# A change to a kernel

A Trainium2 kernel in raw Bass. Each change is traced through the code before it is run; then its result is given, and at the end why.

## The inputs

From the reference program:

~~~python
kernel_name = 'mk_conv_seq_d2_conv_nhwc64_f43b41'
~~~

The reference program's inputs, by name, type and shape:

~~~text
x: float32 [8, 64, 64, 64]
L0_conv_wf: float32 [64, 8]
L0_conv_bf: float32 [8]
L0_conv_wg: float32 [64, 8]
L0_conv_bg: float32 [8]
L0_conv_wh: float32 [64, 64]
L0_conv_bh: float32 [64]
L0_conv_gamma: float32 []
L1_conv_Wq: float32 [64, 64]
L1_conv_bq: float32 [64]
L1_conv_Wk: float32 [64, 64]
L1_conv_bk: float32 [64]
L1_conv_Wv: float32 [64, 64]
L1_conv_bv: float32 [64]
L1_conv_gamma: float32 [1]
~~~

## The kernel

This version passes the check below. Parts that the changes do not touch are left out, as marked.

~~~python
from contextlib import ExitStack
import concourse.bass as bass
from concourse import mybir
F32 = mybir.dt.float32
F16 = mybir.dt.float16
BF16 = mybir.dt.bfloat16
I32 = mybir.dt.int32
ALU = mybir.AluOpType
ACT = mybir.ActivationFunctionType
AX_X = mybir.AxisListType.X
ds = bass.ds
P = 128
BANK = 512
EXPONENT_BITS = 0x7F800000
HALF_TOP = 14
def attention_pair_kernel(nc, x, wf, bf, wg, bg, wh, bh, gamma0, wq, bq, wk, bk, wv, bv, gamma1, out):
    B, H, W, C = x.shape
    N = H * W
    CK = wf.shape[1]
    T = N // P
    C1 = C + 1
    NQ = N // BANK
    CH = 2 * BANK
    NCH = N // CH
    BPC = CH // P
    KS = 9 * CK
    KM = KS + 3
    MROW = 64
    GFW = 2 * CK
    PW = GFW + C
    TR = BANK // P
    RND = T // TR
    RT = T // BPC
    ATN = N // BANK
    ATS = T * ATN
    U0 = 8
    U1 = 2 * NCH
# ... lines 38 to 41 left out
    FREE = 1
    EARLY = U0 // 4
    LAST = T - U0
    MROW_AT = LAST + 2
    TURN_AT = LAG0 + 1
    SUMS = 4
    SQ = CH // SUMS
    GROUP = 4
    ADDS = T // GROUP * (GROUP - 1) - 1
    TILES = BPC * ATN
# ... lines 52 to 55 left out
    with ExitStack() as ctx:
        def sb(name, shape, dt):
            return ctx.enter_context(nc.sbuf_tensor(name, shape, dt))
        def sem(name):
            return ctx.enter_context(nc.semaphore(name))
        score_banks = ctx.enter_context(nc.psum_tensor("score_banks", [P, 4, BANK], F32))
        sum_banks = ctx.enter_context(nc.psum_tensor("sum_banks", [P, 4, BANK], F32))
        x_in = sb("x_in", [P, T + BPC, C], F32)
        x_mid = sb("x_mid", [P, T, C], F32)
        x_tr = sb("x_tr", [C1, N], F32)
        w0 = sb("w0", [C1, PW], F32)
        w1 = sb("w1", [C1, 2, C], F32)
        w1s = sb("w1s", [C1, 2 * C], F32)
        w1v = sb("w1v", [C1, C], F32)
        w_row = sb("w_row", [C1, 1], F32)
        x_abs = sb("x_abs", [C1, 1], F32)
        bound_in = sb("bound_in", [C1, 1], F32)
        gammas = sb("gammas", [P, 2], F32)
        ident = sb("ident", [P, P], F32)
        ident_b = sb("ident_b", [P, P], BF16)
        ones = sb("ones", [C1, 1], F32)
# ... lines 77 to 94 left out
        att0 = sb("att0", [P, BPC, C], F32)
        e_whole = sb("e_whole", [P, U1, CH], F32)
        o_tr = sb("o_tr", [P, NCH, BANK], F32)
        q_split = sb("q_split", [P, N], F16)
        k_high = sb("k_high", [P, N], F16)
        k_low = sb("k_low", [P, N], F16)
        v1 = sb("v1", [P, T, C], F32)
        v_scaled = sb("v_scaled", [P, 2, NCH, C], F32)
        no_bias = sb("no_bias", [P, 1], F32)
        bound = sb("bound", [P, 1], F32)
        pow2 = sb("pow2", [P, 1], F32)
        inv_pow2 = sb("inv_pow2", [P, 1], F32)
        up = sb("up", [P, 1], F32)
        down1 = sb("down1", [P, 1], F32)
        down = sb("down", [P, 1], F32)
        neg_down = sb("neg_down", [P, 1], F32)
        chunk_max = sb("chunk_max", [P, 2, NCH], F32)
        exp_bias = sb("exp_bias", [P, U1], F32)
        row_max1 = sb("row_max1", [P, 2], F32)
        below_max = sb("below_max", [P, 2, NCH], F32)
        chunk_w = sb("chunk_w", [P, 2, NCH], F32)
        part_sum = sb("part_sum", [P, 2, NCH], F32)
        part_scr = sb("part_scr", [P, NCH], F32)
        row_sum1 = sb("row_sum1", [P, 2], F32)
        inv_sum1 = sb("inv_sum1", [P, 2], F32)
        norm_w = sb("norm_w", [P, 2, NCH], F32)
        w_in, x_loaded, y_stored = sem("w_in"), sem("x_loaded"), sem("y_stored")
        ident_zero, ident_f, ident_ready, const_ready = sem("ident_zero"), sem("ident_f"), sem("ident_ready"), sem("const_ready")
# ... lines 123 to 128 left out
        max_split, mrow_ps, mrow_sb = sem("max_split"), sem("mrow_ps"), sem("mrow_sb")
        st_ready, exp0_done, pv0_done = sem("st_ready"), sem("exp0_done"), sem("pv0_done")
        att0_ready, x_mid_ready = sem("att0_ready"), sem("x_mid_ready")
        bound_sent, bound_ps, w1s_ready = sem("bound_sent"), sem("bound_ps"), sem("w1s_ready")
        v1_ps, v1_sb = sem("v1_ps"), sem("v1_sb")
        qk_ps, high_done, low_done = sem("qk_ps"), sem("high_done"), sem("low_done")
        k_copied = [sem(f"k_copied_{j}") for j in range(NCH)]
        s_ready, bias_ready, exp1_done, pv1_done = sem("s_ready"), sem("bias_ready"), sem("exp1_done"), sem("pv1_done")
        below_ready, chunk_w_ready, y_ready = sem("below_ready"), sem("chunk_w_ready"), sem("y_ready")
        dve_step = sem("dve_step")
        v0_copied, d0_copied, turned0 = sem("v0_copied"), sem("d0_copied"), sem("turned0")
        e_added = sem("e_added")
        v_scaled_ready = sem("v_scaled_ready")
        o_act, o_dve, o_ps = sem("o_act"), sem("o_dve"), sem("o_ps")
        block = ctx.enter_context(nc.Block())
        N_W = 14
        def wait_x_tr(eng, image, layer, r=RT - 1):
            eng.wait_ge(xt_act[layer], image * RT + r + 1)
            eng.wait_ge(xt_dve[layer], image * RT + r + 1)
        def loads(image, early=False):
            return image + 1 if early else image * 2
        g_cols = g_tr[:, :, :].rearrange("k a n -> k (a n)")
        g_blocks = g_stack[:, :, :, :].rearrange("p a t c -> p (a t) c")
        def on_pool(i):
            return i % GROUP != GROUP - 1
        def adds_with(i):
            return max((GROUP - 1) * (i // GROUP) + i % GROUP, 1)
        def half_of_blocks(r, odd):
            return x_tr[0:C, r * CH:(r + 1) * CH].rearrange("c (k a n) -> c k a n", a=2, n=P)[:, :, odd, :]
        def half_of_chunk(slot, odd):
            return e_whole[:, slot, :].rearrange("p (k a n) -> p k a n", a=2, n=P)[:, :, odd, :]
        @block.sync
        def _(sp):
            def load(image, first_block):
                sp.dma_start(x_in[:, first_block:first_block + T, :], x_t[image]).then_inc(x_loaded, 16)
            for col, w_, b_ in ((0, wg, bg), (CK, wf, bf), (GFW, wh, bh)):
                n = w_.shape[1]
                sp.dma_start(w0[0:C, col:col + n], w_).then_inc(w_in, 16)
                sp.dma_start(w0[C:C1, col:col + n], b_.unsqueeze(0)).then_inc(w_in, 16)
            load(0, 0)
            for k, w_, b_ in ((0, wq, bq), (1, wk, bk)):
                sp.dma_start(w1[0:C, k, :], w_).then_inc(w_in, 16)
                sp.dma_start(w1[C:C1, k, :], b_.unsqueeze(0)).then_inc(w_in, 16)
            sp.dma_start(w1v[0:C, :], wv).then_inc(w_in, 16)
            sp.dma_start(w1v[C:C1, :], bv.unsqueeze(0)).then_inc(w_in, 16)
            sp.dma_start(gammas[:, 0:1], gamma0.partition_broadcast(P)).then_inc(w_in, 16)
            sp.dma_start(gammas[:, 1:2], gamma1.partition_broadcast(P)).then_inc(w_in, 16)
            sp.wait_ge(xt_ps[0], RT)
            load(1 % B, 0)
            sp.wait_ge(xt_ps[0], 2 * RT)
            load(0, BPC)
            with sp.Fori(0, B) as image:
                ahead, following = (image + 2) % B, (image + 1) % B
                sp.wait_ge(x_mid_ready, image * NCH + NCH - 1 + FREE)
                load(ahead, 0)
                sp.wait_ge(xt_ps[1], (image + 1) * RT)
                load(following, BPC)
                for j in range(NCH):
                    cols = slice(j * CH, (j + 1) * CH)
                    for part, done in ((k_high, high_done), (k_low, low_done)):
                        sp.wait_ge(done, 2 * (image * NQ + (j + 1) * (CH // BANK)))
                        sp.dma_start(part[0:C, cols], part[C:P, cols]).then_inc(k_copied[j], 16)
                for j in range(NCH):
                    sp.wait_ge(y_ready, image * NCH + j + 1 + FREE)
                    sp.dma_start(out_t[image, :, j * BPC:(j + 1) * BPC, :],
                                 x_mid[:, j * BPC:(j + 1) * BPC, :]).then_inc(y_stored, 16)
            sp.wait_ge(x_loaded, (3 + 2 * B) * 16)
            sp.wait_ge(y_stored, 16 * (NCH * B + FREE))
        @block.gpsimd
        def _(pool):
            nc.gpsimd.memset(ident[:], 0.0).then_inc(ident_zero, 1)
            pool.wait_ge(ident_zero, 1)
            nc.gpsimd.affine_select(out=ident[:], in_=ident[:], compare_op=ALU.not_equal, fill=1.0, base=0,
                                    pattern=[[-1, P]], channel_multiplier=1).then_inc(ident_f, 1)
# ... lines 203 to 213 left out
            nc.gpsimd.memset(credit[:, 4:5], 0.0).then_inc(pv1_done, FREE_E1)
            nc.gpsimd.memset(no_bias[:], 0.0).then_inc(const_ready, 1)
            for n, (free, by) in enumerate(((y_ready, FREE), (att0_ready, FREE), (x_mid_ready, FREE), (y_stored, 16 * FREE))):
                nc.gpsimd.memset(credit[:, 8 + n:9 + n], 0.0).then_inc(free, by)
            nc.gpsimd.memset(zeros[:], 0.0).then_inc(const_ready, 1)
            pool.wait_ge(const_ready, 9)
            def stack_g(image, par):
                for k in range(3):
                    pool.wait_ge(piece_ready, image * 3 + k + 1)
                    dst = g_stack[:, par, :, 3 * CK * k:3 * CK * (k + 1)].rearrange("p t (r c) -> p t r c", r=3)
                    src = piece[k][:, :, 0:CK].unsqueeze(2).to_broadcast([P, T, 3, CK])
                    one = ones_b[:, :].unsqueeze(2).unsqueeze(3).to_broadcast([P, T, 3, CK])
                    nc.gpsimd.tensor_tensor(dst, src, one, ALU.mult).then_inc(g_stacked, 1)
            def add_probs(image, q, i):
                step = image * NCH * T + q * T + i
# ... lines 229 to 238 left out
            def residual(image, q):
                pool.wait_ge(x_loaded, 16 * (2 * image + 3))
                pool.wait_ge(y_stored, (image * NCH + FREE) * 16)
                pool.wait_ge(att0_ready, image * NCH + q + 1 + FREE)
                nc.gpsimd.tensor_tensor(x_mid[:, q * BPC:(q + 1) * BPC, :], att0[:, :, :],
                                        x_in[:, (q + 1) * BPC:(q + 2) * BPC, :], ALU.add).then_inc(x_mid_ready, 1)
# ... lines 245 to 257 left out
        def _(pe):
# ... lines 259 to 268 left out
            def project0(image, par, early):
                pe.wait_ge(x_loaded, 16 * loads(image, early))
                transposes(image, 0, x_in)
                for r in range(RND):
                    if r < RT:
                        wait_x_tr(pe, image, 0, r)
                    if r >= 4:
                        pe.wait_ge(pj_act if r % 2 == 0 else pj_dve, image * (RND // 2) + (r - 4) // 2 + 1)
                    for k in range(TR):
                        t = r * TR + k
                        mm = nc.tensor.matmul(score_banks[:, r % 4, k * P:k * P + PW], x_tr[:, t * P:(t + 1) * P],
                                              w0[:, :], start=True, stop=True)
                    mm.then_inc(pj_ps, 1)
            def transpose_stacks(image, par, rounds=range(NCH)):
                for r in rounds:
                    for src, stacked, used, ready, which in ((f_stack, f_stacked, ft_sb, ft_ps, 0),
                                                             (g_stack, g_stacked, gt_sb, gt_ps, 1)):
                        if r == 0:
                            pe.wait_ge(stacked, (image + 1) * 3)
                        if r >= 2:
                            pe.wait_ge(used, image * NCH + r - 1)
                        bank = sum_banks[0:KM, 2 * (r % 2) + which, :].bitcast(BF16)
                        rows = KM if which == 0 else KS
                        for k in range(BPC):
                            t = r * BPC + k
                            blk = src[:, t, 0:rows] if which == 0 else src[:, par, t, 0:rows]
                            mm = nc.tensor.transpose(bank[0:rows, k * P:(k + 1) * P], blk, ident_b[:, :])
                        mm.then_inc(ready, 1)
            def max_pass_tiles(ahead, blk, js, banks=2):
                image, par, q = ahead
                for j in js:
                    pe.wait_ge(a_used, image * ATS + q * TILES + blk * ATN + j + 1 + FREE_A - banks)
                    nc.tensor.matmul(sum_banks[:, (2 + j % banks) % 4, :], g_tr[0:KS, par, ds(q * CH + blk * P, P)],
                                     f_tr[0:KS, par, j * BANK:(j + 1) * BANK], start=True, stop=True).then_inc(a_ready, 1)
# ... lines 303 to 317 left out
            def open_sums(banks):
                for j in range(banks):
                    nc.tensor.matmul(sum_banks[:, j, :], zeros[:, :],
                                     zeros[:, :].unsqueeze(1).to_broadcast([P, BANK // P, P]), start=True, stop=True,
                                     skip_group_check=True)
# ... lines 323 to 354 left out
            def after(image, par, q):
                return (image, par, q) if q < NCH else (image + 1, 1 - par, q - NCH)
# ... lines 357 to 383 left out
            def scores1(image, i, k, u):
                pe.wait_ge(exp1_done, image * STEPS1 + k + 1)
                for h in range(2):
                    col = (u % NCH) * CH + h * BANK
                    bank = score_banks[:, 2 * (u % 2) + h, :]
                    nc.tensor.matmul(bank, q_split[:, ds(i * P, P)], k_high[:, col:col + BANK], start=True, stop=False)
                    mm = nc.tensor.matmul(bank, q_split[:, ds(i * P, P)], k_low[:, col:col + BANK],
                                          start=False, stop=True)
                mm.then_inc(s_ready, 1)
            def values1(image, t, u):
                t, u = t + u // U1, u % U1
                i, j = t * 2 + u // NCH, u % NCH
                if j == 0:
                    pe.wait_ge(v_scaled_ready, image * T + i + 1)
                pe.wait_ge(exp1_done, image * STEPS1 + t * U1 + u + 1 + FREE_S1)
                for half in range(2):
                    mm = nc.tensor.matmul(sum_banks[half * C:(half + 1) * C, j, :].rearrange("c (k n) -> c k n", n=P),
                                          v_scaled[:, u // NCH, j, :], half_of_chunk(u, half),
                                          start=False, stop=True, skip_group_check=True)
                mm.then_inc(pv1_done, 1)
            def turn_back(image):
                for j in range(NCH):
                    pe.wait_ge(o_act if j % 2 == 0 else o_dve, image * (NCH // 2) + j // 2 + 1)
                    for k in range(BANK // P):
                        mm = nc.tensor.transpose(sum_banks[:, j, k * P:(k + 1) * P], o_tr[:, j, k * P:(k + 1) * P],
                                                 ident[:, :])
                    mm.then_inc(o_ps, 1)
            pe.wait_ge(ident_ready, 1)
            pe.wait_ge(const_ready, 9)
            pe.wait_ge(w_in, 16 * N_W)
            for image in range(2):
                project0(image, image, True)
# ... lines 416 to 424 left out
            def image_steps(image, par):
# ... lines 426 to 433 left out
                for r in range(NCH):
                    wait_x_tr(pe, image, 1, r)
                    for k in range(BPC):
                        t = r * BPC + k
                        mm = nc.tensor.matmul(score_banks[:, r, k * C:(k + 1) * C], x_tr[:, t * P:(t + 1) * P],
                                              w1v[:, :], start=True, stop=True)
                    mm.then_inc(v1_ps, 1)
                    if r == NCH - 2:
                        pe.wait_ge(bound_sent, image + 1)
                        nc.tensor.matmul(sum_banks[:, 0, 0:1], bound_in[:, :].to_broadcast([C1, P]), ones[:, :],
                                         start=True, stop=True).then_inc(bound_ps, 1)
                pe.wait_ge(w1s_ready, image + 1)
                pe.wait_ge(mrow_sb, (image + 1) * NCH + 1)
                pe.wait_ge(att0_ready, (image + 1) * NCH + FREE)
                pe.wait_ge(a_used, ((image + 1) * NCH + 1) * TILES + EARLY * ATN + FREE_A)
                for c in range(NQ):
                    if c < 4:
                        pe.wait_ge(v1_sb, image * NCH + c + 1)
                    else:
                        pe.wait_ge(low_done, 2 * (image * NQ + c - 3))
                    nc.tensor.matmul(score_banks[:, c % 4, :], w1s[:, :], x_tr[:, c * BANK:(c + 1) * BANK],
                                     start=True, stop=True).then_inc(qk_ps, 1)
                def steps1(t, first):
                    for u in range(U1):
                        if first and u < 2:
                            pe.wait_ge(low_done, 2 * ((image + 1) * NQ - 2 + 2 * u))
                        if first and u < NCH:
                            pe.wait_ge(k_copied[u], 32 * (image + 1))
                        scores1(image, t * 2 + u // NCH, t * U1 + u, u)
                        if first and 0 < u <= NCH:
                            transpose_stacks(image + 2, par, [u - 1])
                        if first and u == LAG1:
                            pe.wait_ge(ft_sb, (image + 3) * NCH)
                            pe.wait_ge(gt_sb, (image + 3) * NCH)
                            open_sums(NCH)
                        if not first or u >= LAG1:
                            values1(image, t, u - LAG1)
                steps1(0, True)
                with pe.Fori(1, T // 2) as t:
                    steps1(t, False)
                for u in range(U1 - LAG1, U1):
                    values1(image, T // 2 - 1, u)
                turn_back(image)
# ... lines 477 to 480 left out
        def _(act):
            def transposed(image, layer):
                for r in range(RT):
                    act.wait_ge(xt_ps[layer], image * RT + r + 1)
                    nc.scalar.copy(half_of_blocks(r, 0), score_banks[0:C, r, :].rearrange("c (k n) -> c k n", n=P)
                                   ).then_inc(xt_act[layer], 1)
            def max_rows(chunk, place):
                act.wait_ge(mrow_ps, chunk + 1)
                nc.scalar.copy(g_cols[MROW:KM, place * CH:(place + 1) * CH].rearrange("p (a n) -> p a n", a=2),
                               sum_banks[MROW:KM, 2:4, :]).then_inc(mrow_sb, 1)
            def copy_values0(image, q):
                act.wait_ge(pv0_done, (image * NCH + q + 1) * T + FREE_E0)
                nc.scalar.copy(v_sb[:, :], sum_banks[:, 0, :]).then_inc(v0_copied, 1)
# ... lines 494 to 509 left out
            def project0(image, par):
                transposed(image, 0)
                for r in range(0, RND, 2):
                    act.wait_ge(pj_ps, image * RND + r + 1)
                    nc.scalar.copy(proj[:, par, r * TR:(r + 1) * TR, 0:PW],
                                   score_banks[:, r % 4, :].rearrange("p (k n) -> p k n", k=TR)[:, :, 0:PW]
                                   ).then_inc(pj_act, 1)
            def stack_f(image):
                for k in range(3):
                    act.wait_ge(piece_ready, image * 3 + k + 1)
                    dst = f_stack[:, :, 0:KS].rearrange("p t (r k c) -> p t r k c", r=3, k=3)[:, :, :, k, :]
                    src = piece[k][:, :, CK:GFW].unsqueeze(2).to_broadcast([P, T, 3, CK])
                    nc.scalar.copy(dst, src).then_inc(f_stacked, 1)
            def transposed_f(image, par, rounds=range(NCH)):
                for r in rounds:
                    act.wait_ge(ft_ps, image * NCH + r + 1)
                    nc.scalar.copy(f_tr[0:KM, par, r * CH:(r + 1) * CH],
                                   sum_banks[0:KM, 2 * (r % 2), :].bitcast(BF16)).then_inc(ft_sb, 1)
            act.wait_ge(const_ready, 9)
            for image in range(2):
                project0(image, image)
                stack_f(image)
                transposed_f(image, image)
            max_rows(0, 0)
            def image_steps(image, par):
# ... lines 535 to 539 left out
                for r in range(NCH):
                    act.wait_ge(v1_ps, image * NCH + r + 1)
                    nc.scalar.copy(v1[:, r * BPC:(r + 1) * BPC, :],
                                   score_banks[:, r, :].rearrange("p (k c) -> p k c", k=BPC)).then_inc(v1_sb, 1)
                    if r == NCH - 2:
                        stack_f(image + 2)
                for c in range(NQ):
                    act.wait_ge(qk_ps, image * NQ + c + 1)
                    for dst, rows in ((q_split, slice(0, C)), (k_high, slice(C, P))):
                        nc.scalar.copy(dst[rows, c * BANK:(c + 1) * BANK], score_banks[rows, c % 4, :]
                                       ).then_inc(high_done, 1)
                def steps1(t, first):
                    for u in range(U1):
                        step = image * STEPS1 + t * U1 + u
                        act.wait_ge(bias_ready, step + 1)
                        act.wait_ge(pv1_done, step + 1)
                        nc.scalar.activation(e_whole[:, u, :].rearrange("p (a n) -> p a n", a=2),
                                             score_banks[:, 2 * (u % 2):2 * (u % 2) + 2, :],
                                             ACT.Exp, bias=exp_bias[:, u:u + 1], scale=down[:, 0:1],
                                             accum_out=part_sum[:, u // NCH, u % NCH:u % NCH + 1]
                                             ).then_inc(exp1_done, 1)
                        if u % NCH == NCH - 1:
                            odd = u // NCH
                            act.wait_ge(below_ready, image * T + t * 2 + odd + 1)
                            nc.scalar.activation(chunk_w[:, odd, :], below_max[:, odd, :], ACT.Exp
                                                 ).then_inc(chunk_w_ready, 1)
                        if first and 0 < u <= NCH:
                            transposed_f(image + 2, par, [u - 1])
                steps1(0, True)
                with act.Fori(1, T // 2) as t:
                    steps1(t, False)
                act.wait_ge(pv1_done, (image + 1) * STEPS1 + FREE_E1)
                for j in range(0, NCH, 2):
                    nc.scalar.copy(o_tr[:, j, :], sum_banks[:, j, :]).then_inc(o_act, 1)
            with act.Fori(0, B // 2) as two:
                for par in range(2):
                    image_steps(two * 2 + par, par)
        @block.vector
        def _(dve):
            class Chain:
                base, n = 0, 0
                def count(self, ins):
                    ins.then_inc(dve_step, 1)
                    self.n += 1
                def link(self, ins):
                    self.count(ins)
                    self.wait()
                def wait(self):
                    dve.wait_ge(dve_step, self.base + self.n)
            chain = Chain()
            nc.vector.memset(x_tr[C:C1, :], 1.0).then_inc(const_ready, 1)
            nc.vector.memset(x_abs[C:C1, :], 1.0).then_inc(const_ready, 1)
            dve.wait_ge(w_in, 16 * N_W)
            chain.link(nc.vector.tensor_reduce(w_row[:, :], w1[:, :, :], mybir.AxisListType.XY, ALU.add,
                                               apply_absolute_value=True))
            START = chain.n
            LINK_PIECES, LINK_MAX, LINK_ATT = 2, 4, 2
            LINK_BOUND, LINK_CHUNK, LINK_BELOW, LINK_W = 8, 1, 1, 3
            LINK_BLOCK = NCH * LINK_CHUNK + LINK_BELOW + LINK_W
            L0 = NCH * (LINK_MAX + LINK_ATT)
            BETWEEN = LINK_PIECES + LINK_BOUND
            PER_IMAGE = L0 + BETWEEN + T * LINK_BLOCK
            def transposed(image, layer):
                for r in range(RT):
                    dve.wait_ge(xt_ps[layer], image * RT + r + 1)
                    nc.vector.tensor_copy(half_of_blocks(r, 1), score_banks[C:P, r, :]
                                          .rearrange("c (k n) -> c k n", n=P)).then_inc(xt_dve[layer], 1)
            def block_max(chunk, blk, js, banks=2):
                for j in js:
                    dve.wait_ge(a_ready, chunk * TILES + blk * ATN + j + 1)
                    nc.vector.reduce_max(tile_max[:, blk, j:j + 1], sum_banks[:, (2 + j % banks) % 4, :], AX_X
                                         ).then_inc(a_used, 1)
            def copy_sums0(image, q):
                dve.wait_ge(pv0_done, (image * NCH + q + 1) * T + FREE_E0)
                nc.vector.tensor_copy(d_sb[:, :], sum_banks[:, 1, 0:SQ]).then_inc(d0_copied, 1)
# ... lines 615 to 648 left out
            def rebase(value):
                chain.base, chain.n = value, 0
            def project0(image, par):
                transposed(image, 0)
                for r in range(1, RND, 2):
                    dve.wait_ge(pj_ps, image * RND + r + 1)
                    nc.vector.tensor_copy(proj[:, par, r * TR:(r + 1) * TR, 0:PW],
                                          score_banks[:, r % 4, :].rearrange("p (k n) -> p k n", k=TR)[:, :, 0:PW]
                                          ).then_inc(pj_dve, 1)
            def pieces(image, par):
                dve.wait_ge(pj_dve, (image + 1) * (RND // 2))
                dve.wait_ge(pj_act, (image + 1) * (RND // 2))
                src = proj[:, par, :, 0:GFW]
                for k in range(3):
                    nc.vector.tensor_copy(piece[k][:, :, :], src).then_inc(piece_ready, 1)
                    if k < 2:
                        dve.wait_ge(piece_ready, image * 3 + k + 1)
                        chain.link(nc.vector.tensor_tensor(src, src, piece[k][:, :, :], ALU.subtract))
            def transposed_g(image, par, rounds=range(NCH)):
                for r in rounds:
                    dve.wait_ge(gt_ps, image * NCH + r + 1)
                    nc.vector.tensor_copy(g_tr[0:KS, par, r * CH:(r + 1) * CH],
                                          sum_banks[0:KS, 2 * (r % 2) + 1, :].bitcast(BF16)).then_inc(gt_sb, 1)
            dve.wait_ge(const_ready, 9)
            for image in range(2):
                rebase(image * LINK_PIECES + START)
                project0(image, image)
# ... lines 676 to 685 left out
            def image_steps(image, par):
# ... lines 687 to 693 left out
                rebase(start + L0)
                project0(image + 2, par)
                transposed(image, 1)
                wait_x_tr(dve, image, 1)
                chain.link(nc.vector.tensor_reduce(x_abs[0:C, :], x_tr[0:C, :], AX_X, ALU.max, apply_absolute_value=True))
                nc.vector.tensor_tensor(bound_in[:, :], x_abs[:, :], w_row[:, :], ALU.mult).then_inc(bound_sent, 1)
                pieces(image + 2, par)
                dve.wait_ge(bound_ps, image + 1)
                chain.link(nc.vector.tensor_scalar(bound[:, :], sum_banks[:, 0, 0:1], 2.0 ** -100, None, ALU.max))
                chain.link(nc.vector.tensor_scalar(pow2[:, :].bitcast(I32), bound[:, :].bitcast(I32), EXPONENT_BITS,
                                                   None, ALU.bitwise_and))
                chain.link(nc.vector.reciprocal(inv_pow2[:, :], pow2[:, :]))
                chain.link(nc.vector.tensor_scalar(up[:, :], inv_pow2[:, :], 2.0 ** HALF_TOP, None, ALU.mult))
                chain.link(nc.vector.tensor_scalar(down1[:, :], pow2[:, :], 2.0 ** -HALF_TOP, None, ALU.mult))
                chain.link(nc.vector.tensor_tensor(down[:, :], down1[:, :], down1[:, :], ALU.mult))
                chain.link(nc.vector.tensor_scalar(neg_down[:, :], down[:, :], -1.0, None, ALU.mult))
                nc.vector.tensor_scalar(w1s[:, :], w1[:, :, :].rearrange("p a c -> p (a c)"), up[0:C1, 0:1], None,
                                        ALU.mult).then_inc(w1s_ready, 1)
                for c in range(NQ):
                    dve.wait_ge(high_done, 2 * (image * NQ + c + 1))
                    cols = slice(c * BANK, (c + 1) * BANK)
                    nc.vector.tensor_tensor(q_split[C:P, cols], score_banks[0:C, c % 4, :], q_split[0:C, cols],
                                            ALU.subtract).then_inc(low_done, 1)
                    nc.vector.tensor_tensor(k_low[C:P, cols], score_banks[C:P, c % 4, :], k_high[C:P, cols],
                                            ALU.subtract).then_inc(low_done, 1)
                assert chain.n == BETWEEN
                def weigh_chunks(i, par):
                    dve.wait_ge(chunk_w_ready, image * T + i + 1)
                    dve.wait_ge(exp1_done, image * STEPS1 + (i + 1) * NCH + FREE_S1)
                    chain.link(nc.vector.tensor_tensor_reduce(
                        out=part_scr[:, :], in0=part_sum[:, par, :], in1=chunk_w[:, par, :], scale=1.0, scalar=0.0,
                        op0=ALU.mult, op1=ALU.add, accum_out=row_sum1[:, par:par + 1]))
                    chain.link(nc.vector.reciprocal(inv_sum1[:, par:par + 1], row_sum1[:, par:par + 1]))
                    chain.count(nc.vector.tensor_scalar(norm_w[:, par, :], chunk_w[:, par, :], inv_sum1[:, par:par + 1],
                                                       None, ALU.mult))
                def weigh_values(i, par):
                    dve.wait_ge(pv1_done, image * NCH * T + i * NCH + FREE_E1 - NCH)
                    nc.vector.tensor_tensor(v_scaled[:, par, :, :],
                                            v1[:, i, :].unsqueeze(1).to_broadcast([P, NCH, C]),
                                            norm_w[:, par, :].unsqueeze(2).to_broadcast([P, NCH, C]), ALU.mult
                                            ).then_inc(v_scaled_ready, 1)
                def steps1(t, first):
                    for u in range(U1):
                        k = image * NCH * T + t * U1 + u
                        odd, j = u // NCH, u % NCH
                        dve.wait_ge(s_ready, k + 1)
                        chain.link(nc.vector.reduce_max(chunk_max[:, odd, j:j + 1],
                                                        score_banks[:, 2 * (u % 2):2 * (u % 2) + 2, :]
                                                        .rearrange("p a n -> p (a n)"), AX_X))
                        nc.vector.tensor_scalar(exp_bias[:, u:u + 1], chunk_max[:, odd, j:j + 1], neg_down[:, 0:1],
                                                None, ALU.mult).then_inc(bias_ready, 1)
                        if j == NCH - 1:
                            chain.link(nc.vector.reduce_max(row_max1[:, odd:odd + 1], chunk_max[:, odd, :], AX_X))
                            nc.vector.tensor_scalar(below_max[:, odd, :], chunk_max[:, odd, :],
                                                    row_max1[:, odd:odd + 1], down[:, 0:1], ALU.subtract, ALU.mult
                                                    ).then_inc(below_ready, 1)
                        if first and 0 < u <= NCH:
                            transposed_g(image + 2, par, [u - 1])
                        if not (first and odd == 0):
                            if j == 0:
                                weigh_chunks(t * 2 + odd - 1, 1 - odd)
                            elif j == 1:
                                weigh_values(t * 2 + odd - 1, 1 - odd)
# ... lines 757 to 762 left out
                    assert chain.n == 2 * LINK_BLOCK
                rebase(start + PER_IMAGE - LINK_W)
                weigh_chunks(T - 1, 1)
                chain.wait()
                weigh_values(T - 1, 1)
                dve.wait_ge(pv1_done, (image + 1) * STEPS1 + FREE_E1)
                for j in range(1, NCH, 2):
                    nc.vector.tensor_copy(o_tr[:, j, :], sum_banks[:, j, :]).then_inc(o_dve, 1)
                for j in range(NCH):
                    dve.wait_ge(o_ps, image * NCH + j + 1)
                    blocks = slice(j * BPC, (j + 1) * BPC)
                    nc.vector.scalar_tensor_tensor(
# ... lines 775 to 780 left out
_INS = ['x', 'L0_conv_wf', 'L0_conv_bf', 'L0_conv_wg', 'L0_conv_bg', 'L0_conv_wh', 'L0_conv_bh', 'L0_conv_gamma',
        'L1_conv_Wq', 'L1_conv_bq', 'L1_conv_Wk', 'L1_conv_bk', 'L1_conv_Wv', 'L1_conv_bv', 'L1_conv_gamma']
def kernel(**inputs):
# ... lines 784 to 789 left out
    for name in _INS:
        a = _np.ascontiguousarray(inputs[name])
        arrays[f"in_{name}_dram"] = a
        args.append(nc.dram_tensor(f"in_{name}_dram", a.shape, _mybir.dt.from_np(a.dtype), kind="ExternalInput").ap())
    shape = tuple(inputs['x'].shape)
    args.append(nc.dram_tensor("out_0_dram", shape, _mybir.dt.float32, kind="ExternalOutput").ap())
# ... lines 796 to 799 left out
~~~

## The check

Each version is built for the chip and then run in the instruction-level simulator with its race detector on. The run must end, and the outputs must be finite and agree with the reference within bounds. A version can fail by a data race, a semaphore race, a deadlock, NaN or inf, wrong values, a read of memory that it has not written, or a refusal by the build. The simulator fills memory that was never written with NaN and refuses most reads of bytes that still belong to an earlier tile.

## Change 1, to the kernel above

~~~diff
--- before.py
+++ after.py
@@ -64,12 +64,8 @@
         x_mid = sb("x_mid", [P, T, C], F32)
         x_tr = sb("x_tr", [C1, N], F32)
         w0 = sb("w0", [C1, PW], F32)
-        w1 = sb("w1", [C1, 2, C], F32)
-        w1s = sb("w1s", [C1, 2 * C], F32)
+        w1 = sb("w1", [C1, 2, 2, C], F32)
         w1v = sb("w1v", [C1, C], F32)
-        w_row = sb("w_row", [C1, 1], F32)
-        x_abs = sb("x_abs", [C1, 1], F32)
-        bound_in = sb("bound_in", [C1, 1], F32)
         gammas = sb("gammas", [P, 2], F32)
         ident = sb("ident", [P, P], F32)
         ident_b = sb("ident_b", [P, P], BF16)
@@ -95,23 +91,13 @@
         att0 = sb("att0", [P, BPC, C], F32)
         e_whole = sb("e_whole", [P, U1, CH], F32)
         o_tr = sb("o_tr", [P, NCH, BANK], F32)
-        q_split = sb("q_split", [P, N], F16)
-        k_high = sb("k_high", [P, N], F16)
-        k_low = sb("k_low", [P, N], F16)
+        q2 = sb("q2", [P, N], F32)
+        k2 = sb("k2", [P, N // 2], F32)
         v1 = sb("v1", [P, T, C], F32)
         v_scaled = sb("v_scaled", [P, 2, NCH, C], F32)
         no_bias = sb("no_bias", [P, 1], F32)
-        bound = sb("bound", [P, 1], F32)
-        pow2 = sb("pow2", [P, 1], F32)
-        inv_pow2 = sb("inv_pow2", [P, 1], F32)
-        up = sb("up", [P, 1], F32)
-        down1 = sb("down1", [P, 1], F32)
-        down = sb("down", [P, 1], F32)
-        neg_down = sb("neg_down", [P, 1], F32)
-        chunk_max = sb("chunk_max", [P, 2, NCH], F32)
-        exp_bias = sb("exp_bias", [P, U1], F32)
-        row_max1 = sb("row_max1", [P, 2], F32)
-        below_max = sb("below_max", [P, 2, NCH], F32)
+        neg_max = sb("neg_max", [P, 2, NCH], F32)
+        neg_row1 = sb("neg_row1", [P, 2], F32)
         chunk_w = sb("chunk_w", [P, 2, NCH], F32)
         part_sum = sb("part_sum", [P, 2, NCH], F32)
         part_scr = sb("part_scr", [P, NCH], F32)
@@ -129,19 +115,17 @@
         max_split, mrow_ps, mrow_sb = sem("max_split"), sem("mrow_ps"), sem("mrow_sb")
         st_ready, exp0_done, pv0_done = sem("st_ready"), sem("exp0_done"), sem("pv0_done")
         att0_ready, x_mid_ready = sem("att0_ready"), sem("x_mid_ready")
-        bound_sent, bound_ps, w1s_ready = sem("bound_sent"), sem("bound_ps"), sem("w1s_ready")
         v1_ps, v1_sb = sem("v1_ps"), sem("v1_sb")
-        qk_ps, high_done, low_done = sem("qk_ps"), sem("high_done"), sem("low_done")
-        k_copied = [sem(f"k_copied_{j}") for j in range(NCH)]
+        q_ps, k_ps, q_act, k_dve = sem("q_ps"), sem("k_ps"), sem("q_act"), sem("k_dve")
         s_ready, bias_ready, exp1_done, pv1_done = sem("s_ready"), sem("bias_ready"), sem("exp1_done"), sem("pv1_done")
-        below_ready, chunk_w_ready, y_ready = sem("below_ready"), sem("chunk_w_ready"), sem("y_ready")
+        row_ready, chunk_w_ready, y_ready = sem("row_ready"), sem("chunk_w_ready"), sem("y_ready")
         dve_step = sem("dve_step")
         v0_copied, d0_copied, turned0 = sem("v0_copied"), sem("d0_copied"), sem("turned0")
         e_added = sem("e_added")
         v_scaled_ready = sem("v_scaled_ready")
         o_act, o_dve, o_ps = sem("o_act"), sem("o_dve"), sem("o_ps")
         block = ctx.enter_context(nc.Block())
-        N_W = 14
+        N_W = 18
         def wait_x_tr(eng, image, layer, r=RT - 1):
             eng.wait_ge(xt_act[layer], image * RT + r + 1)
             eng.wait_ge(xt_dve[layer], image * RT + r + 1)
@@ -167,8 +151,9 @@
                 sp.dma_start(w0[C:C1, col:col + n], b_.unsqueeze(0)).then_inc(w_in, 16)
             load(0, 0)
             for k, w_, b_ in ((0, wq, bq), (1, wk, bk)):
-                sp.dma_start(w1[0:C, k, :], w_).then_inc(w_in, 16)
-                sp.dma_start(w1[C:C1, k, :], b_.unsqueeze(0)).then_inc(w_in, 16)
+                for copy in range(2):
+                    sp.dma_start(w1[0:C, k, copy, :], w_).then_inc(w_in, 16)
+                    sp.dma_start(w1[C:C1, k, copy, :], b_.unsqueeze(0)).then_inc(w_in, 16)
             sp.dma_start(w1v[0:C, :], wv).then_inc(w_in, 16)
             sp.dma_start(w1v[C:C1, :], bv.unsqueeze(0)).then_inc(w_in, 16)
             sp.dma_start(gammas[:, 0:1], gamma0.partition_broadcast(P)).then_inc(w_in, 16)
@@ -183,11 +168,6 @@
                 load(ahead, 0)
                 sp.wait_ge(xt_ps[1], (image + 1) * RT)
                 load(following, BPC)
-                for j in range(NCH):
-                    cols = slice(j * CH, (j + 1) * CH)
-                    for part, done in ((k_high, high_done), (k_low, low_done)):
-                        sp.wait_ge(done, 2 * (image * NQ + (j + 1) * (CH // BANK)))
-                        sp.dma_start(part[0:C, cols], part[C:P, cols]).then_inc(k_copied[j], 16)
                 for j in range(NCH):
                     sp.wait_ge(y_ready, image * NCH + j + 1 + FREE)
                     sp.dma_start(out_t[image, :, j * BPC:(j + 1) * BPC, :],
@@ -216,7 +196,7 @@
             for n, (free, by) in enumerate(((y_ready, FREE), (att0_ready, FREE), (x_mid_ready, FREE), (y_stored, 16 * FREE))):
                 nc.gpsimd.memset(credit[:, 8 + n:9 + n], 0.0).then_inc(free, by)
             nc.gpsimd.memset(zeros[:], 0.0).then_inc(const_ready, 1)
-            pool.wait_ge(const_ready, 9)
+            pool.wait_ge(const_ready, 8)
             def stack_g(image, par):
                 for k in range(3):
                     pool.wait_ge(piece_ready, image * 3 + k + 1)
@@ -384,11 +364,9 @@
             def scores1(image, i, k, u):
                 pe.wait_ge(exp1_done, image * STEPS1 + k + 1)
                 for h in range(2):
-                    col = (u % NCH) * CH + h * BANK
-                    bank = score_banks[:, 2 * (u % 2) + h, :]
-                    nc.tensor.matmul(bank, q_split[:, ds(i * P, P)], k_high[:, col:col + BANK], start=True, stop=False)
-                    mm = nc.tensor.matmul(bank, q_split[:, ds(i * P, P)], k_low[:, col:col + BANK],
-                                          start=False, stop=True)
+                    rows = slice(h * C, (h + 1) * C)
+                    mm = nc.tensor.matmul(score_banks[:, 2 * (u % 2) + h, :], q2[rows, i * P:(i + 1) * P],
+                                          k2[rows, (u % NCH) * BANK:(u % NCH + 1) * BANK], start=True, stop=True)
                 mm.then_inc(s_ready, 1)
             def values1(image, t, u):
                 t, u = t + u // U1, u % U1
@@ -409,7 +387,7 @@
                                                  ident[:, :])
                     mm.then_inc(o_ps, 1)
             pe.wait_ge(ident_ready, 1)
-            pe.wait_ge(const_ready, 9)
+            pe.wait_ge(const_ready, 8)
             pe.wait_ge(w_in, 16 * N_W)
             for image in range(2):
                 project0(image, image, True)
@@ -438,28 +416,33 @@
                         mm = nc.tensor.matmul(score_banks[:, r, k * C:(k + 1) * C], x_tr[:, t * P:(t + 1) * P],
                                               w1v[:, :], start=True, stop=True)
                     mm.then_inc(v1_ps, 1)
-                    if r == NCH - 2:
-                        pe.wait_ge(bound_sent, image + 1)
-                        nc.tensor.matmul(sum_banks[:, 0, 0:1], bound_in[:, :].to_broadcast([C1, P]), ones[:, :],
-                                         start=True, stop=True).then_inc(bound_ps, 1)
-                pe.wait_ge(w1s_ready, image + 1)
                 pe.wait_ge(mrow_sb, (image + 1) * NCH + 1)
                 pe.wait_ge(att0_ready, (image + 1) * NCH + FREE)
                 pe.wait_ge(a_used, ((image + 1) * NCH + 1) * TILES + EARLY * ATN + FREE_A)
-                for c in range(NQ):
-                    if c < 4:
-                        pe.wait_ge(v1_sb, image * NCH + c + 1)
+                for c in range(NQ // 2):
+                    if c < 2:
+                        pe.wait_ge(v1_sb, image * NCH + 2 * c + 2)
                     else:
-                        pe.wait_ge(low_done, 2 * (image * NQ + c - 3))
-                    nc.tensor.matmul(score_banks[:, c % 4, :], w1s[:, :], x_tr[:, c * BANK:(c + 1) * BANK],
-                                     start=True, stop=True).then_inc(qk_ps, 1)
+                        pe.wait_ge(q_act, image * NQ + 2 * c - 2)
+                    for odd in range(2):
+                        cols = slice((2 * c + odd) * BANK, (2 * c + odd + 1) * BANK)
+                        nc.tensor.matmul(score_banks[:, 2 * (c % 2) + odd, :],
+                                         w1[:, 0, :, :].rearrange("p a c -> p (a c)"), x_tr[:, cols],
+                                         start=True, stop=True).then_inc(q_ps, 1)
+                    for odd in range(2):
+                        cols = slice((2 * c + odd) * BANK, (2 * c + odd + 1) * BANK)
+                        mm = nc.tensor.matmul(sum_banks[odd * C:(odd + 1) * C, c, :], w1[:, 1, odd, :], x_tr[:, cols],
+                                              start=True, stop=True, skip_group_check=True)
+                    mm.then_inc(k_ps, 1)
                 def steps1(t, first):
                     for u in range(U1):
                         if first and u < 2:
-                            pe.wait_ge(low_done, 2 * ((image + 1) * NQ - 2 + 2 * u))
+                            pe.wait_ge(q_act, (image + 1) * NQ - 2 + 2 * u)
                         if first and u < NCH:
-                            pe.wait_ge(k_copied[u], 32 * (image + 1))
+                            pe.wait_ge(k_dve, image * NCH + u + 1)
                         scores1(image, t * 2 + u // NCH, t * U1 + u, u)
+                        if first and u == 1:
+                            pe.wait_ge(k_dve, (image + 1) * NCH)
                         if first and 0 < u <= NCH:
                             transpose_stacks(image + 2, par, [u - 1])
                         if first and u == LAG1:
@@ -468,9 +451,8 @@
                             open_sums(NCH)
                         if not first or u >= LAG1:
                             values1(image, t, u - LAG1)
-                steps1(0, True)
-                with pe.Fori(1, T // 2) as t:
-                    steps1(t, False)
+                for t in range(T // 2):
+                    steps1(t, t == 0)
                 for u in range(U1 - LAG1, U1):
                     values1(image, T // 2 - 1, u)
                 turn_back(image)
@@ -525,7 +507,7 @@
                     act.wait_ge(ft_ps, image * NCH + r + 1)
                     nc.scalar.copy(f_tr[0:KM, par, r * CH:(r + 1) * CH],
                                    sum_banks[0:KM, 2 * (r % 2), :].bitcast(BF16)).then_inc(ft_sb, 1)
-            act.wait_ge(const_ready, 9)
+            act.wait_ge(const_ready, 8)
             for image in range(2):
                 project0(image, image)
                 stack_f(image)
@@ -544,10 +526,8 @@
                     if r == NCH - 2:
                         stack_f(image + 2)
                 for c in range(NQ):
-                    act.wait_ge(qk_ps, image * NQ + c + 1)
-                    for dst, rows in ((q_split, slice(0, C)), (k_high, slice(C, P))):
-                        nc.scalar.copy(dst[rows, c * BANK:(c + 1) * BANK], score_banks[rows, c % 4, :]
-                                       ).then_inc(high_done, 1)
+                    act.wait_ge(q_ps, image * NQ + c + 1)
+                    nc.scalar.copy(q2[:, c * BANK:(c + 1) * BANK], score_banks[:, c % 4, :]).then_inc(q_act, 1)
                 def steps1(t, first):
                     for u in range(U1):
                         step = image * STEPS1 + t * U1 + u
@@ -555,14 +535,14 @@
                         act.wait_ge(pv1_done, step + 1)
                         nc.scalar.activation(e_whole[:, u, :].rearrange("p (a n) -> p a n", a=2),
                                              score_banks[:, 2 * (u % 2):2 * (u % 2) + 2, :],
-                                             ACT.Exp, bias=exp_bias[:, u:u + 1], scale=down[:, 0:1],
+                                             ACT.Exp, bias=neg_max[:, u // NCH, u % NCH:u % NCH + 1],
                                              accum_out=part_sum[:, u // NCH, u % NCH:u % NCH + 1]
                                              ).then_inc(exp1_done, 1)
                         if u % NCH == NCH - 1:
                             odd = u // NCH
-                            act.wait_ge(below_ready, image * T + t * 2 + odd + 1)
-                            nc.scalar.activation(chunk_w[:, odd, :], below_max[:, odd, :], ACT.Exp
-                                                 ).then_inc(chunk_w_ready, 1)
+                            act.wait_ge(row_ready, image * T + t * 2 + odd + 1)
+                            nc.scalar.activation(chunk_w[:, odd, :], neg_max[:, odd, :], ACT.Exp, scale=-1.0,
+                                                 bias=neg_row1[:, odd:odd + 1]).then_inc(chunk_w_ready, 1)
                         if first and 0 < u <= NCH:
                             transposed_f(image + 2, par, [u - 1])
                 steps1(0, True)
@@ -588,16 +568,13 @@
                     dve.wait_ge(dve_step, self.base + self.n)
             chain = Chain()
             nc.vector.memset(x_tr[C:C1, :], 1.0).then_inc(const_ready, 1)
-            nc.vector.memset(x_abs[C:C1, :], 1.0).then_inc(const_ready, 1)
             dve.wait_ge(w_in, 16 * N_W)
-            chain.link(nc.vector.tensor_reduce(w_row[:, :], w1[:, :, :], mybir.AxisListType.XY, ALU.add,
-                                               apply_absolute_value=True))
-            START = chain.n
+            START = 0
             LINK_PIECES, LINK_MAX, LINK_ATT = 2, 4, 2
-            LINK_BOUND, LINK_CHUNK, LINK_BELOW, LINK_W = 8, 1, 1, 3
-            LINK_BLOCK = NCH * LINK_CHUNK + LINK_BELOW + LINK_W
+            LINK_W = 3
+            LINK_BLOCK = LINK_W
             L0 = NCH * (LINK_MAX + LINK_ATT)
-            BETWEEN = LINK_PIECES + LINK_BOUND
+            BETWEEN = LINK_PIECES
             PER_IMAGE = L0 + BETWEEN + T * LINK_BLOCK
             def transposed(image, layer):
                 for r in range(RT):
@@ -669,7 +646,7 @@
                     dve.wait_ge(gt_ps, image * NCH + r + 1)
                     nc.vector.tensor_copy(g_tr[0:KS, par, r * CH:(r + 1) * CH],
                                           sum_banks[0:KS, 2 * (r % 2) + 1, :].bitcast(BF16)).then_inc(gt_sb, 1)
-            dve.wait_ge(const_ready, 9)
+            dve.wait_ge(const_ready, 8)
             for image in range(2):
                 rebase(image * LINK_PIECES + START)
                 project0(image, image)
@@ -694,28 +671,10 @@
                 rebase(start + L0)
                 project0(image + 2, par)
                 transposed(image, 1)
-                wait_x_tr(dve, image, 1)
-                chain.link(nc.vector.tensor_reduce(x_abs[0:C, :], x_tr[0:C, :], AX_X, ALU.max, apply_absolute_value=True))
-                nc.vector.tensor_tensor(bound_in[:, :], x_abs[:, :], w_row[:, :], ALU.mult).then_inc(bound_sent, 1)
                 pieces(image + 2, par)
-                dve.wait_ge(bound_ps, image + 1)
-                chain.link(nc.vector.tensor_scalar(bound[:, :], sum_banks[:, 0, 0:1], 2.0 ** -100, None, ALU.max))
-                chain.link(nc.vector.tensor_scalar(pow2[:, :].bitcast(I32), bound[:, :].bitcast(I32), EXPONENT_BITS,
-                                                   None, ALU.bitwise_and))
-                chain.link(nc.vector.reciprocal(inv_pow2[:, :], pow2[:, :]))
-                chain.link(nc.vector.tensor_scalar(up[:, :], inv_pow2[:, :], 2.0 ** HALF_TOP, None, ALU.mult))
-                chain.link(nc.vector.tensor_scalar(down1[:, :], pow2[:, :], 2.0 ** -HALF_TOP, None, ALU.mult))
-                chain.link(nc.vector.tensor_tensor(down[:, :], down1[:, :], down1[:, :], ALU.mult))
-                chain.link(nc.vector.tensor_scalar(neg_down[:, :], down[:, :], -1.0, None, ALU.mult))
-                nc.vector.tensor_scalar(w1s[:, :], w1[:, :, :].rearrange("p a c -> p (a c)"), up[0:C1, 0:1], None,
-                                        ALU.mult).then_inc(w1s_ready, 1)
-                for c in range(NQ):
-                    dve.wait_ge(high_done, 2 * (image * NQ + c + 1))
-                    cols = slice(c * BANK, (c + 1) * BANK)
-                    nc.vector.tensor_tensor(q_split[C:P, cols], score_banks[0:C, c % 4, :], q_split[0:C, cols],
-                                            ALU.subtract).then_inc(low_done, 1)
-                    nc.vector.tensor_tensor(k_low[C:P, cols], score_banks[C:P, c % 4, :], k_high[C:P, cols],
-                                            ALU.subtract).then_inc(low_done, 1)
+                for c in range(NCH):
+                    dve.wait_ge(k_ps, image * NCH + c + 1)
+                    nc.vector.tensor_copy(k2[:, c * BANK:(c + 1) * BANK], sum_banks[:, c, :]).then_inc(k_dve, 1)
                 assert chain.n == BETWEEN
                 def weigh_chunks(i, par):
                     dve.wait_ge(chunk_w_ready, image * T + i + 1)
@@ -727,6 +686,7 @@
                     chain.count(nc.vector.tensor_scalar(norm_w[:, par, :], chunk_w[:, par, :], inv_sum1[:, par:par + 1],
                                                        None, ALU.mult))
                 def weigh_values(i, par):
+                    chain.wait()
                     dve.wait_ge(pv1_done, image * NCH * T + i * NCH + FREE_E1 - NCH)
                     nc.vector.tensor_tensor(v_scaled[:, par, :, :],
                                             v1[:, i, :].unsqueeze(1).to_broadcast([P, NCH, C]),
@@ -737,16 +697,13 @@
                         k = image * NCH * T + t * U1 + u
                         odd, j = u // NCH, u % NCH
                         dve.wait_ge(s_ready, k + 1)
-                        chain.link(nc.vector.reduce_max(chunk_max[:, odd, j:j + 1],
-                                                        score_banks[:, 2 * (u % 2):2 * (u % 2) + 2, :]
-                                                        .rearrange("p a n -> p (a n)"), AX_X))
-                        nc.vector.tensor_scalar(exp_bias[:, u:u + 1], chunk_max[:, odd, j:j + 1], neg_down[:, 0:1],
-                                                None, ALU.mult).then_inc(bias_ready, 1)
+                        nc.vector.tensor_reduce(neg_max[:, odd, j:j + 1], score_banks[:, 2 * (u % 2):2 * (u % 2) + 2, :]
+                                                .rearrange("p a n -> p (a n)"), AX_X, ALU.max, negate=True
+                                                ).then_inc(bias_ready, 1)
                         if j == NCH - 1:
-                            chain.link(nc.vector.reduce_max(row_max1[:, odd:odd + 1], chunk_max[:, odd, :], AX_X))
-                            nc.vector.tensor_scalar(below_max[:, odd, :], chunk_max[:, odd, :],
-                                                    row_max1[:, odd:odd + 1], down[:, 0:1], ALU.subtract, ALU.mult
-                                                    ).then_inc(below_ready, 1)
+                            dve.wait_ge(bias_ready, k + 1)
+                            nc.vector.tensor_reduce(neg_row1[:, odd:odd + 1], neg_max[:, odd, :], AX_X, ALU.min
+                                                    ).then_inc(row_ready, 1)
                         if first and 0 < u <= NCH:
                             transposed_g(image + 2, par, [u - 1])
                         if not (first and odd == 0):
@@ -763,7 +720,6 @@
                     assert chain.n == 2 * LINK_BLOCK
                 rebase(start + PER_IMAGE - LINK_W)
                 weigh_chunks(T - 1, 1)
-                chain.wait()
                 weigh_values(T - 1, 1)
                 dve.wait_ge(pv1_done, (image + 1) * STEPS1 + FREE_E1)
                 for j in range(1, NCH, 2):
~~~

### Trace

1. Hunks in order.
- Buffers: w1 becomes [65,2,2,64]; w1s, w_row, x_abs and bound_in go. q_split, k_high and k_low are replaced by q2 [128,N] F32 and k2 [128,N/2] F32. neg_max and neg_row1 replace the bound, exp_bias and below_max group.
- Semaphores: q_ps, k_ps, q_act, k_dve and row_ready are new. N_W goes from 14 to 18.
- SP: w1 is loaded in two copies, and the k_copied DMAs go.
- const_ready waits change from 9 to 8 on Pool, PE, ACT and DVE.
- PE: scores1 uses two 64-row matmuls. Q goes to score_banks, K to sum_banks, and the t loop is unrolled.
- ACT: q2 copy, exp with neg_max as bias, chunk_w with scale -1 and bias neg_row1.
- DVE: the bound chain goes, k2 copies and negated maxima arrive, and the LINK constants and chain.wait change.

2. Numbers. The name and the four-bank indexing by j < NCH give C=64, N=4096, T=32, NQ=8, NCH=4, U1=8, RT=4. Old q/k storage was 3×8192 B per partition. The new storage is 16384+8192 B, the same. w1 grows 512 B and w1s frees 512 B. Space closes.

3. Startup counts. w_in: six w0 DMAs, 2×2×2=8 for w1, two for w1v, two gammas, which is 18 = N_W. const_ready loses exactly the x_abs memset, so 8 is consistent with the earlier 9. The `ones` tensor merely goes unused in the printed lines.

4. Does the layout give the same scores? `w1[:, 0, :, :].rearrange("p a c -> p (a c)")` is [65,128] with Q twice, so q2 rows 0:64 and 64:128 both hold Q. K for columns (2c+odd)*512 lands at partitions odd*64, bank c, and is copied to k2 columns c*512. scores1 at u=1, h=1 reads k2[64:128, 512:1024], which is K columns 1536:2048. The old col was 1024+512=1536. They match. For u=7, u%NCH=3 and h=1 give columns 3584:4096, the last.

5. Are the matmuls legal? Operands start at partition 0 or 64 on both sides, and free size is 512 fp32, one bank. The two h values are different row tiles. The Trainium skill's tensor and PSUM material says different row tiles must not write one bank together; here they write banks 2(u%2) and 2(u%2)+1. At u+1 the other pair is used, and bank reuse waits for exp. K writes from column tiles 0 and 64 touch different quadrants, so start=True on one does not clear the other. Closed.

6. Score-bank reuse during projection. c=0 waits v1_sb ≥ 4·image+2 and writes banks 0,1; c=1 waits 4 and writes 2,3. c=2 waits q_act ≥ 8·image+2, so copies 0 and 1 have left banks 0,1; c=3 waits 4. ACT copy c waits q_ps ≥ 8·image+c+1 and reads bank c%4, equal to 2(c'%2)+odd for index 2c'+odd. steps1 at u=0 waits for 6 copies (banks 0,1 last read by copies 4,5), and u=1 waits for 8. q2 columns 0:128 come from copy 0, so they are ready; later blocks follow the wait for 8.

7. Sum-bank reuse. K now writes banks 0..3. Who might still read them? The waits on mrow_sb (ACT read of banks 2,3), att0_ready for all four chunks, and a_used for all tiles through the early ones stand before the loop. The bodies of layer 0 (turn0, values0, chunk0) are left out, so exact readers are not visible. These same waits formerly protected the stack transposes, which write all four banks at u=1 to 4. DVE copies bank c after k_ps ≥ 4·image+c+1. scores1 at u<4 waits k_dve ≥ 4·image+u+1. Before the first transpose, at u==1, the new wait requires (image+1)·4, so all four banks are drained. Closed by that line.

8. q2 and k2 overwrites next image: ACT and DVE wait on q_ps and k_ps, incremented by matmuls behind all old scores; the skill says matmuls complete in program order. Closed.

9. Negated max. neg_max[odd,j] holds -max, and exp(x-max) uses it as bias. neg_row1 is the min of the four, -rowmax. chunk_w is exp(-neg_max+neg_row1)=exp(max_j-rowmax), at most 1. negate=True is taken as negating the result; the Trainium skill does not say. The reduce over neg_max follows its last write on the same engine, where the skill warns of stale reads; `dve.wait_ge(bias_ready, k + 1)` stands between. The only printed increments of bias_ready are one per step, so step 3 waits for 4 and the last step for 128(image+1), matching.

10. neg_max reuse. The slot is rewritten 8 steps later. chunk_w for odd=0 runs after step 3, and weigh_chunks at u=4 waits chunk_w_ready before the rewrite at the next t. For odd=1 the wait comes at next u=0, and the rewrite at u=4. The exp read is covered too, since scores reuse waits exp1_done. neg_row1 follows the same path.

11. Chain counts. `pieces` links twice, so n=2=BETWEEN. The first steps1 runs weigh_chunks once, 3 steps; each later t runs it twice, 6=2·LINK_BLOCK. With the tail, 3+15·6+3=96=T·3. The rebase for the loop is left out, but the old first trip made 13=2·8-3 and the new makes 3=2·3-3, so the same formula holds. Is norm_w still waited for now that reduce_max is not linked? `chain.wait()` inside weigh_values supplies it, at j=1 and the tail. chunk_w and part_sum overwrites follow row_ready and bias_ready issued after that wait.

12. Removed edges. DVE's wait_x_tr served a read that is gone. DVE reads v1 in weigh_values: ACT's v1 copies precede exp, and DVE waits exp1_done and chunk_w_ready. PE's w1s_ready wait covered w1s and DVE's read of the bound in sum bank 0, both gone; the banks that the v1 matmuls wrote are freed by the v1_sb waits. SP's k_copied waits guarded only those DMAs; x_in loads and y stores keep their own.

13. Deadlock. ACT at r=2 waits for piece_ready; DVE reaches pieces after transposed(image,1), needing only earlier PE transposes. DVE then waits k_ps, which PE issues after v1_sb and q_act, both from ACT. No cycle. The unrolled PE loop keeps trip order t=0..15 and the same exp1_done and pv1_done values.

14. Weighing. No fault stands. The riskiest new access is K's use of the sum banks, before the stack transposes overwrite them; `pe.wait_ge(k_dve, (image + 1) * NCH)` closes it, with the retained layer-0 waits on the front side. Residual risk lies in left-out lines and the negate option. A pass is forecast.

Verdict before the run: it passes the check (chance of passing: 86 in 100).

### Result

The version passed the check. It also gave the right result on a Trainium2 chip.

## Why change 1 passed

A near version failed with a data race:

~~~text
RaceCondition: Single-core race (core 0)
READ(norm_w) without proper synchronization with prior op WRITE(norm_w) which is DVE instruction #447, but this READ is only synchronized with DVE instructions through #446.
Prior Instruction I-13478 : DVE TensorScalarPtr wait:S[dve_step]>=R[DVE_tmp_13475] out=[dt.float32@norm_w_set:[[8, 128], [1, 4]]] in=[dt.float32@chunk_w_set:[[8, 128], [1, 4]], dt.float32@inv_sum1_set:[[2, 128], [1, 1]]] op0=AluOpType.mult reverse0=False op1=AluOpType.bypass reverse1=False apply_transpose=False is_tensor_scalar_addr=False is_scalar_tensor_tensor=False is_tensor_tensor_scan=False negate_second_output=False  update:S[dve_step]++1
[cut]
~~~

From that version to this one:

~~~diff
--- before.py
+++ after.py
@@ -687,4 +687,5 @@
                                                        None, ALU.mult))
                 def weigh_values(i, par):
+                    chain.wait()
                     dve.wait_ge(pv1_done, image * NCH * T + i * NCH + FREE_E1 - NCH)
                     nc.vector.tensor_tensor(v_scaled[:, par, :, :],
@@ -720,5 +721,4 @@
                 rebase(start + PER_IMAGE - LINK_W)
                 weigh_chunks(T - 1, 1)
-                chain.wait()
                 weigh_values(T - 1, 1)
                 dve.wait_ge(pv1_done, (image + 1) * STEPS1 + FREE_E1)
~~~

The version most easily breaks at `norm_w`. `weigh_chunks` ends with `chain.count`, which increments `dve_step` but does not wait. In the kernel before change 1, the in-loop wait came from the linked `reduce_max` of the next step, and the tail had its own `chain.wait()`. Change 1 replaces that `reduce_max` with a `tensor_reduce` that increments `bias_ready` and waits on nothing in the chain. So at j == 1, without a further wait, nothing orders the `norm_w` read of `weigh_values` after its write.

The passing version puts `chain.wait()` first in `weigh_values`, which serves both the loop and the tail. The near version had it only in the tail. Its message names this pair: the `norm_w` write is DVE instruction #447, a multiply of `chunk_w` by `inv_sum1`, and the read is synchronised only through #446. That fits a last wait on the linked `reciprocal`, likely #446.

The rule is in the message and in the Trainium skill's vector engine page: program order on that engine does not make a read after a write safe.

The rest of the chain is consistent: 3 + 15·6 + 3 = 96 = T·3. The bank reuse is kept by `pe.wait_ge(k_dve, (image + 1) * NCH)` before the first stack transpose. The chip result for the passing version is given; no chip run of the near version is shown.

The trace in hindsight. The forecast was right. Step 11 decided it: it asked whether `norm_w` is still waited for and found `chain.wait()` in `weigh_values`. Step 14 instead named the sum banks as the riskiest access; no run shown tests that.

Step 12 is false in "SP's k_copied waits": SP waited on `high_done` and `low_done` and incremented `k_copied`; PE waited on `k_copied`.

Step 13 is false in "needing only earlier PE transposes" as the condition to reach and finish `pieces`: `project0(image + 2, par)` comes first and waits on `pj_ps`, and `pieces` waits on `pj_dve` and `pj_act`.

Steps 7, 11 and 13 rest partly on left-out lines: the layer-0 bank readers, the loop rebase, and the earlier ACT work. Step 9 guessed at `negate=True`; the passing result supports its reading.

To carry over. When a linked instruction is replaced by one that no longer waits on the chain, list every earlier `chain.count` result that its wait also covered, and check that each later read has its own wait.
